# A change to a kernel

A Trainium2 kernel in Tile. Each change is traced through the code before it is run; then its result is given, and at the end why.

## The inputs

From the reference program:

~~~python
kernel_name = 'mk_cond_seq_d2_seqx_r2_6e005e'
~~~

The reference program's inputs, by name, type and shape:

~~~text
x: float32 [2, 2048, 512]
cond_1024: float32 [2, 512]
mask_BxSxSx11_ik0: int32 [2, 2048, 2048, 11]
L0_cond_Wq: float32 [512, 512]
L0_cond_bq: float32 [512]
L0_cond_Wk: float32 [512, 512]
L0_cond_bk: float32 [512]
L0_cond_Wv: float32 [512, 512]
L0_cond_bv: float32 [512]
L0_cond_Wo: float32 [512, 512]
L0_cond_bo: float32 [512]
L0_cond_Wln1: float32 [512, 1024]
L0_cond_bln1: float32 [1024]
L0_cond_Wln2: float32 [512, 1024]
L0_cond_bln2: float32 [1024]
L0_cond_W1: float32 [512, 2048]
L0_cond_b1: float32 [2048]
L0_cond_W2: float32 [2048, 512]
L0_cond_b2: float32 [512]
L1_cond_W_self: float32 [512, 1024]
L1_cond_b_self: float32 [512]
L1_cond_w_bias: float32 [11]
L1_cond_b_bias: float32 []
L1_cond_Wq: float32 [2, 512, 512]
L1_cond_bq: float32 [2, 512]
L1_cond_Wk: float32 [2, 512, 512]
L1_cond_bk: float32 [2, 512]
L1_cond_Wout: float32 [2, 16, 32, 512]
L1_cond_bout: float32 [2, 512]
~~~

## The kernel

This version passes the check below. Parts that the changes do not touch are left out, as marked.

~~~python
import math
from collections import deque
from contextlib import ExitStack, contextmanager
import concourse.bass as bass
import concourse.tile as tile
from concourse import mybir
from concourse.bass import ds, ts
from concourse.masks import make_identity
from concourse._compat import with_exitstack
F32 = mybir.dt.float32
F32R = mybir.dt.float32r
F16 = mybir.dt.float16
BF16 = mybir.dt.bfloat16
I32 = mybir.dt.int32
# ... lines 15 to 19 left out
P = 128
B, S, D = 2, 2048, 512
KC = D // P
H, HD = 16, 32
NG = H // 4
FF = 2048
NFC = FF // P
NT = S // P
TB = 512
NTB = S // TB
NU = NTB * NT // 2
VC = 1 + 2 * HD
# ... lines 32 to 37 left out
SCALE = 1.0 / math.sqrt(HD)
# ... lines 39 to 42 left out
EQ = 4
# ... lines 44 to 51 left out
        box, at = [], ap.offset
# ... lines 53 to 80 left out
        self.tile, self.writes, self.reads, self.all = tile, [], [], set()
        self.before = last.all if last is not None else ()
class Order:
    LATENCY = {"PE": dict(PE=0, ACT=230, DVE=290, POOL=270, SP=100),
# ... lines 85 to 89 left out
        self.tc, self.on, self.gate = tc, False, None
# ... lines 91 to 95 left out
    def add(self, engine, call, name, args, kw):
# ... lines 97 to 110 left out
        c, op.after = cost(engine, name, outs[0], ins, kw)
        op.cost += c
        op.kind = kind(engine, name, args, ins)
        def wait(other, read=False):
            if other is op:
                return
            if other.engine == engine and not other.after:
                late = self.LATENCY[engine][engine] if read else 0
            else:
                late = self.LATENCY[other.engine][engine] + other.after
# ... lines 121 to 155 left out
    def flush(self):
# ... lines 157 to 159 left out
        def ready(op):
            t = max((d.start + late + (d.wait if late else 0) for d, late in op.deps.items()),
# ... lines 162 to 174 left out
        while len(done) < len(self.ops):
# ... lines 176 to 191 left out
            if op.after:
                late = 0.0 if e == "SP" else 690.0
                begin = op.start + LAUNCH + late
                op.wait = max(0.0, self.data - begin)
                self.data = max(self.data, begin) + op.after - DONE - late
            done.append(op)
            for n in op.next:
# ... lines 199 to 202 left out
        for op in done:
# ... lines 204 to 207 left out
            op.calls = op.next = op.deps = None
# ... lines 209 to 214 left out
def kind(engine, name, args, ins):
    if engine == "PE":
        wide = ins[0].dtype not in (F16, BF16)
        return F32 if wide else SHORT if math.prod(c for _, c in args[0].ap[1:]) < 128 else HALF
    if engine == "ACT" and name == "activation":
        f = args[2]
        return None if f in (AF.Identity, AF.Relu, AF.Square) else f
    return None
def cost(engine, name, out, ins, kw):
# ... lines 224 to 227 left out
        after = math.prod(c for _, c in out.ap) * size / rate
# ... lines 229 to 241 left out
    fast = name in ("tensor_copy", "tensor_scalar", "memset") and not psum
    return 66 + (0.525 if fast else 1.05) * n_in + 60 * min(pointers, 2), 0.0
class Engine:
    def __init__(self, order, name, engine):
        self.order, self.name, self.engine = order, name, engine
    def __getattr__(self, name):
# ... lines 248 to 250 left out
        return lambda *args, **kw: self.order.add(self.name, call, name, args, kw)
# ... lines 252 to 257 left out
        slot = ring[i % len(ring)]
        t = self.pool.tile(shape, dtype, name=name, tag=slot)
        self.order.home[t.tensor.name] = slot
        return t
def places():
    w = lambda *ranges: [f"w{i}" for a, b in ranges for i in range(a, b)]
    h = lambda *ranges: [f"h{i}" for a, b in ranges for i in range(a, b)]
    el = [f"el{i}" for i in range(4)]
# ... lines 266 to 276 stand in the diff
        "wg": w((5, 7)), "x": w((7, 9)), "kf": ["h8"], "uf": ["l1"], "vf": ["vf0"], "qf": ["vf0"],
        "hf": ["vf0"],
        "m2": ["m2_0", "m2_1"], "m1": ["m1_0", "m1_1"], "tr": ["tr_0", "tr_1"],
        "rec": ["rec_0", "rec_1"], "mv": ["mv_0", "mv_1"], "rstd": ["rstd_0", "rstd_1"],
        "bn": ["bn_0", "bn_1"],
        "wo": [f"v{i}" for i in range(4)], "xr": ["vf0", "vf1"], "ob": ["h8", "h9"],
        "oo2": w((15, 17)), "x1_a": w((7, 9)), "ob_b": ["l9"], "oo2_b": ["v2"],
# ... lines 284 to 286 left out
        "x1": ["v0", "v1"], "hf_m": ["v3"], "wr": ["ab0", "ab1"] + el[2:4], "gf": el[0:2],
        "g2": ["eh2"], "b2": w((6, 7)), "res": el[2:4] + ["ab0", "ab1"],
# ... lines 289 to 293 left out
        "rwr": ["v3"], "gar": ["h2"], "gmx": ["mv_0", "mv_1"], "gsm": ["tr_0", "tr_1"], "o": el[2:4],
# ... lines 295 to 297 left out
def transformer_then_graph_attention(
    ctx, tc, x, condT, mask, Wq, bqC, Wk, bkC, Wv, bv, Wo, bo, Wln1, bln1C, Wln2, bln2C,
    W1, b1C, W2, b2, WselfN, WselfT, bselfC, brows, wbias, bbias, gWqN, gbqC, gWkT, gbkC,
    gWoutT, kmask, bdmask, out,
):
    nc = tc.nc
    const = ctx.enter_context(tc.tile_pool(name="const", bufs=1))
    dram = ctx.enter_context(tc.tile_pool(name="dram", bufs=1, space=DRAM))
    sb_pool = ctx.enter_context(tc.tile_pool(name="slots", bufs=1))
    ps_pool = ctx.enter_context(tc.tile_pool(name="banks", bufs=1, space=PSUM))
    ident = const.tile([P, P], F32, name="ident", tag="ident")
    make_identity(nc, ident)
    order = Order(tc)
    T, V, A, G, Q = (Engine(order, n, e) for n, e in (
        ("PE", nc.tensor), ("DVE", nc.vector), ("ACT", nc.scalar), ("POOL", nc.gpsimd),
# ... lines 313 to 319 stand in the diff
        return const.tile(shape, dtype, name=name, tag=name)
    def load(t, src):
        Q.dma_start(out=t, in_=src)
        return t
    def copy(eng, dst, src):
        if eng is A:
            A.copy(dst, src)
        elif eng is G:
            G.tensor_scalar(dst, src, 1.0, 0.0, ALU.mult, ALU.add)
        else:
            V.tensor_copy(dst, src)
    def split(hi, lo, src, eh, el):
        copy(eh, hi, src)
        el.tensor_tensor(lo, src, hi if hi.dtype == F16 else hi.bitcast(F32), ALU.subtract)
    def mm3(acc, lh, ll, rh, rl, start, stop):
        T.matmul(acc, lhsT=lh, rhs=rh, start=start, stop=False)
        T.matmul(acc, lhsT=lh, rhs=rl, start=False, stop=False)
        T.matmul(acc, lhsT=ll, rhs=rh, start=False, stop=stop)
    kpf = lambda w: w.rearrange("(k p) f -> p k f", p=P)
    eps = fixed([P, 1], "eps")
    G.memset(eps, EPS)
    mods = fixed([P, 2, 2 * KC, B], "mods")
    qb_c = fixed([P, B, KC, 2], "qb_c")
    gsum = fixed([P, B * NT], "gsum")
    x40 = fixed([P, KC, B, M], "x40")
    qk_dram = [[dram.tile([2, D, S], F16, name=f"qk_{b}_{w}", tag=f"qk_{b}_{w}")
                for w in range(2)] for b in range(B)]
    ud_dram = [dram.tile([2, D, S // 2], F16, name=f"ud_{b}", tag=f"ud_{b}") for b in range(B)]
    h_dram = [[dram.tile([2, KC, P, TB], F32, name=f"h_{b}_{tb}", tag=f"h_{b}_{tb}")
               for tb in range(NTB)] for b in range(B)]
    v_dram = [dram.tile([S, H * VC], F16, name=f"v_{b}", tag=f"v_{b}") for b in range(B)]
    o_dram = [[dram.tile([S, P], F32, name=f"o_{b}_{g}", tag=f"o_{b}_{g}")
               for g in range(NG)] for b in range(B)]
    x1_dram = [dram.tile([TB, D], F32, name=f"x1_{i}", tag=f"x1_{i}") for i in range(B * NTB)]
    x2_dram = [dram.tile([TB, D], F32, name=f"x2_{i}", tag=f"x2_{i}") for i in range(B * NTB)]
    lab_dram = [dram.tile([P, 4 * M], F32, name=f"lab_{i}", tag=f"lab_{i}") for i in range(B * NT)]
    w_dram = [[dram.tile([P, 2 * KC * P], F32, name=f"w_{n}_{g}", tag=f"w_{n}_{g}")
               for g in range(NG)] for n in range(2)]
    vmul_dram = dram.tile([1, D], F32, name="vmul_row", tag="vmul_row")
    cond_dram = dram.tile([B, D], F32, name="cond_row", tag="cond_row")
    row_dram = [dram.tile([P, 32], F16, name=f"row_{n}", tag=f"row_{n}") for n in range(4)]
    def load_x(b, tb, tag):
        return [load(sb(tag, [P, 2, D], F32, f"x_{b}_{tb}_{i}"),
                     x[b, tb * TB + i * TB // 2:tb * TB + (i + 1) * TB // 2, :]
                     .rearrange("(t p) f -> p t f", p=P)) for i in range(2)]
    order.on = True
    cond_t = load(fixed([P, KC, B], "cond_t"), condT)
    bln = [load(fixed([P, 2 * KC], f"bln{i}"), bc) for i, bc in enumerate((bln1C, bln2C))]
# ... lines 368 to 383 stand in the diff
            T.matmul(pm[:, 0:B], lhsT=w(k), rhs=cond_t[:, k, :], start=(k == 0),
                     stop=(k == KC - 1))
        yield
        V.tensor_scalar(mods[:, i, oc, :], pm[:, 0:B], bln[i][:, oc:oc + 1],
                        1.0 if oc < KC else 0.0, ALU.add, ALU.add)
        yield
    n_up = [0]
# ... lines 391 to 402 stand in the diff
    g_c = sb("g_c", [P, KC], F32, "g_c")
# ... lines 404 to 471 stand in the diff
            yield
        for g in range(1, NG):
            for n in range(2):
                store_weights(n, g, split_weights(n, g, "wg_b"))
                yield
    def statistics(src, n, name, mv=None, rs=None):
        mv = sb("mv", [P, n, 2], F32, f"mv_{name}") if mv is None else mv
        rs = sb("rstd", [P, n], F32, f"rs_{name}") if rs is None else rs
        for i in range(n):
            st = sb("bn", [P, 6], F32, f"st_{name}_{i}")
            V.bn_stats(st, src(i))
            V.bn_aggr(mv[:, i, :], st)
            yield mv, rs
        A.activation(rs, mv[:, :, 1], AF.Sqrt, bias=eps)
        V.reciprocal(rs, rs)
        yield mv, rs
    HOLD = "hold"
    def norm_block(ps, xt, ln, b, name, hi, lo, tag, stats=None, lows=(V, G)):
        if stats is None:
            for mv, rs in statistics(lambda t: xt[t // 2][:, t % 2, :], 4, name):
# ... lines 492 to 494 left out
        for t in range(4):
            r = xt[t // 2][:, t % 2, :]
            V.tensor_scalar(r, r, mv[:, t, 0:1], rs[:, t:t + 1], ALU.subtract, ALU.mult)
            if t % 2:
                yield
        for c in range(KC):
            pt = ps()
            for t in range(4):
                T.transpose(pt[:, ts(t, P)], xt[t // 2][:, t % 2, ts(c, P)], ident)
            hf = sb(tag, [P, TB], F32, f"hf_{name}_{c}")
            A.activation(hf, pt, AF.Identity, bias=mods[:, ln, KC + c, b:b + 1],
# ... lines 506 to 515 stand in the diff
        to[b, tb] = features(b, tb, tb % 2 if fast else 0, "")
        hi, lo = to[b, tb]
# ... lines 518 to 525 stand in the diff
            for v in range(2):
                Q.dma_start(out=to[b, tb][v][c].bitcast(F32), in_=h_dram[b][tb][v, c])
    def project(b, tb, ps, hi, lo, fast, groups=range(NG), values=True):
        side = deque()
        def aside():
            if side:
                side.popleft()()
        def product(operands):
            pp = ps()
            for k in range(KC):
                lh, ll, rh, rl = operands(k)
                for v, (a, c) in enumerate(((lh, rh), (lh, rl), (ll, rh))):
                    T.matmul(pp, lhsT=a, rhs=c, start=(k == 0 and v == 0),
# ... lines 539 to 542 left out
        def scaled(w, g, pp, tag):
            t = sb(tag, [P, TB], F32, f"{tag}_{b}_{tb}_{g}")
            A.activation(t, pp, AF.Identity, bias=bqk[:, w, g:g + 1], scale=qk_scale[:, w, g:g + 1])
            return t
        def finish_q(g, pp, dst):
            qf = scaled(0, g, pp, "qf")
            o2 = sb("qk2", [P, 2, TB], F16, f"q2_{b}_{tb}_{g}")
            def one():
                split(o2[:, 0, :], o2[:, 1, :], qf, V, V)
                Q.dma_start(out=dst, in_=o2)
            side.append(one)
        def finish_k(g, pp, dst):
            kf = scaled(1, g, pp, "kf_a" if fast else "kf")
            o2 = sb("qk2", [P, 2, TB], F16, f"k2_{b}_{tb}_{g}")
            uf = sb("uf", [P, TB // 2], F32, f"uf_{b}_{tb}_{g}")
            u2 = sb("u2", [P, 2, TB // 2], F16, f"u2_{b}_{tb}_{g}")
            def one():
                split(o2[:, 0, :], o2[:, 1, :], kf, V, V)
                Q.dma_start(out=dst, in_=o2)
            def two():
                (V if fast else G).tensor_tensor(uf, kf[:, TB // 2:TB], kf[:, 0:TB // 2],
                                                 ALU.subtract)
            def three():
                copy(V, u2[:, 0], uf)
            def four():
                (V if fast else G).tensor_tensor(u2[:, 1], uf, u2[:, 0], ALU.subtract)
                Q.dma_start(out=ud_dram[b][:, ts(g, P), ts(tb, TB // 2)]
                            .rearrange("v p t -> p v t"), in_=u2)
            side.extend((one, two, three, four))
        for g in groups:
            for w in range(2):
                if fast:
                    wg = w_first[w]
                else:
                    wg = sb("wg", [P, 2, KC, P], F32R, f"wg_{b}_{tb}_{g}_{w}")
                    Q.dma_start(out=wg.bitcast(F32).rearrange("p v k c -> p (v k c)"),
# ... lines 579 to 581 left out
                    yield
                dst = qk_dram[b][w][:, ts(g, P), ts(tb, TB)].rearrange("v p t -> p v t")
                (finish_k if w else finish_q)(g, pp, dst)
                yield
        def finish_v(t, vf):
            vs = sb("vs_a" if fast else "vs", [P, H, VC], F16, f"vs_{b}_{tb}_{t}")
            v3 = vf.rearrange("p (h d) -> p h d", d=HD)
            def high():
# ... lines 590 to 596 stand in the diff
            side.extend((high, low))
        for t in range(4 if values else 0):
            for pp in product(lambda k: (hi[k][:, ts(t, P)], lo[k][:, ts(t, P)],
                                         w_v[0][k // 2][:, k % 2, :],
                                         w_v[1][k // 2][:, k % 2, :])):
                yield
            vf = sb("vf", [P, D], F32, f"vf_{b}_{tb}_{t}")
            V.tensor_tensor(vf, pp, bv_b, ALU.add)
# ... lines 605 to 609 left out
    KS = 3 * HD + 2
# ... lines 611 to 613 left out
    def stacks(i):
        kst[i] = sb(f"w{9 + i}", [KS, 2, 2, TB], F16, f"kst_{i}")
        if i < 2:
            qst[i] = sb(f"w{12 + i}", [KS, 2, 2, TB], F16, f"qst_{i}")
        if i == 0:
            ust.append(sb("w14", [3 * HD, 2, 2, TB], F16, "ust"))
        ones = sb("ones", [2, TB], F16, f"ones_{i}")
        G.memset(ones, ONE)
        for j in range(2):
            for a in range(2):
                Q.dma_start(out=kst[i][3 * HD:KS, j, a], in_=ones)
    hl_p = [fixed([P, 32], f"hl_{i}", F16) for i in range(2)]
    for i in range(2):
        G.memset(hl_p[i], 0.0)
# ... lines 628 to 632 left out
    es, ehs, els = [], [], {}
    def put(dst, src, low):
        for v, part in enumerate((0, 1, 0) if low == 1 else (0, 0, 1)):
            Q.dma_start(out=dst[v * HD:(v + 1) * HD], in_=src[part])
    def load_queries(n, j):
        b, h = heads[n]
        put(qst[n % 2][:, j].rearrange("p a t -> p (a t)"),
            qk_dram[b][0][:, ts(h, HD), ts(j, 2 * TB)], 2)
    def load_keys(n, j):
        b, h = heads[n]
        put(kst[n % 3][:, j].rearrange("p a t -> p (a t)"),
            qk_dram[b][1][:, ts(h, HD), ts(j, 2 * TB)], 1)
    def load_differences(n, j, both=False):
        b, h = heads[n]
        t = slice(j * TB, (j + 1 + both) * TB)
        put(ust[0][:, n % 2].rearrange("p j t -> p (j t)")[:, t], ud_dram[b][:, ts(h, HD), t], 1)
    def load_values(b, g):
        va[b, g] = [sb("va" if i < 2 else "va_rest", [P, min(VT, NT - VT * i), 4 * VC], F16,
                       f"va_{b}_{g}_{i}") for i in range(-(-NT // VT))]
        for i, t in enumerate(va[b, g]):
            r = slice(VT * i * P, min(VT * i + VT, NT) * P)
            Q.dma_start(out=t, in_=v_dram[b][r, g * 4 * VC:(g + 1) * 4 * VC]
                        .rearrange("(t p) c -> p t c", p=P))
    def piece(m):
        return (0, *first[m]) if m < NU else (m // NU, m % NU // 2, m % 2)
    def pair_scores(m, c):
        n, t, half = piece(m)
        mxs[m, c] = bank(f"mx{c}", [P, TB], F32, f"mx{c}_{m}")
        T.matmul(mxs[m, c], lhsT=qst[n % 2][0:3 * HD, t // 8, t % 8 // 4, ts(t % 4, P)],
                 rhs=ust[0][:, n % 2, half] if c else kst[n % 3][0:3 * HD, half, :, 0:TB // 2],
                 start=True, stop=True)
    def magnitude(m):
        ab = sb("ab", [P, TB], F32, f"ab_{m}")
        A.activation(ab, mxs.pop((m, 1)), AF.Relu)
        mxs[m] = ab
    def largest(m):
        n, t, half = piece(m)
        if n not in m2s:
            m2s[n] = sb("m2", [P, NT, 2], F32, f"m2_{n}")
        sums = sb("sums", [P, TB], BF16, f"sums_{m}")
        V.tensor_tensor_reduce(out=sums, in0=mxs.pop((m, 0)), in1=mxs.pop(m), scale=1.0,
                               scalar=-3.4e38, op0=ALU.add, op1=ALU.max,
                               accum_out=m2s[n][:, t, half:half + 1])
    def largest_rows(n, j):
        m1 = sb("m1", [P, 8], F32, f"m1_{n}_{j}")
        V.tensor_reduce(m1, m2s[n][:, j * 8:(j + 1) * 8, :], AX.X, ALU.max)
        V.tensor_scalar(m1, m1, -1.0 / ONE, TOP / ONE, ALU.mult, ALU.add)
        hl = hl_p[j]
        V.tensor_copy(hl[:, 0:8], m1)
        V.tensor_tensor(hl[:, 8:16], m1, hl[:, 0:8], ALU.subtract)
        tr = sb("tr", [P, 32], F16, f"tr_{n}_{j}")
        V.transpose(tr, hl)
        rd = row_dram[n % 2 * 2 + j]
        Q.dma_start(out=rd, in_=tr)
        Q.dma_start(out=qst[n % 2][3 * HD:KS, j].rearrange("v i t -> v (i t)")
                    .rearrange("v (j a c) -> v j a c", a=4, c=32),
                    in_=rd.rearrange("(a v j) c -> v j a c", a=4, v=4)[0:2])
    def scores(i):
        n, qb, kt = i // (2 * NU), i // 2 % NU // 8, i % 16
        sts[i] = bank("st", [P, TB], F32, f"st_{i}")
        T.matmul(sts[i], lhsT=kst[n % 3][:, kt // 8, kt % 8 // 4, ts(kt % 4, P)],
# ... lines 694 to 696 left out
    def exponents(i):
        u = i // 2
        gates[u] = A.activation(es[u // EQ % 3][:, u % EQ, ts(i % 2, TB)], sts.pop(i), AF.Exp,
                                scale=SCALE)
    def high_parts(i):
        G.dma_start(out=ehs[i % 3], in_=es[i % 3])
    def low_parts(u):
        e, eh = es[u // EQ % 3][:, u % EQ], ehs[u // EQ % 3][:, u % EQ]
        el = els[u] = sb("el", [P, 2 * TB], F16, f"el_{u}")
        cd = shares(u)
        G.tensor_tensor(el[:, cd:], e[:, cd:], eh[:, cd:], ALU.subtract)
        V.tensor_tensor(el[:, 0:cd], e[:, 0:cd], eh[:, 0:cd], ALU.subtract)
    def weigh(u):
# ... lines 710 to 712 left out
        eh, el = ehs[u // EQ % 3][:, u % EQ], els.pop(u)
        if kp == 0:
            avs[0] = bank("av", [P, 4, VC], F32, f"av_{n}_{qb}")
        av = avs[0]
        with order.together("PE"):
            for a in range(2):
                kt = 2 * kp + a
                v = va[b, g][kt // VT][:, kt % VT, hh * VC:(hh + 1) * VC]
                for q in range(4):
                    qs = slice(a * TB + q * P, a * TB + (q + 1) * P)
                    T.matmul(av[:, q, :], lhsT=eh[:, qs], rhs=v,
                             start=(kp == 0 and a == 0 and q == 0), stop=False,
                             skip_group_check=True)
                    T.matmul(av[:, q, 0:1 + HD], lhsT=el[:, qs], rhs=v[:, 0:1 + HD],
# ... lines 727 to 730 left out
        o = sb("os", [P, 4, HD], F32, f"os_{n}_{qb}")
        V.tensor_reduce(o, av[:, :, 1:VC].rearrange("p q (v d) -> p q d v", v=2), AX.X, ALU.add)
        rec = sb("rec", [P, 4], F32, f"rec_{n}_{qb}")
        V.reciprocal(rec, av[:, :, 0])
        V.tensor_tensor(o, o, rec.unsqueeze(2).to_broadcast([P, 4, HD]), ALU.mult)
        Q.dma_start(
            out=o_dram[b][g][ts(qb, TB), ts(hh, HD)].rearrange("(t p) f -> p t f", p=P), in_=o)
    def loads(u):
        n, i = u // NU, u % NU
        if n + 2 < len(heads):
            if i == 9:
                load_differences(n + 2, 0, both=True)
            if i in (1, 5):
                load_keys(n + 2, i // 4)
            if i in (15, 31):
                load_queries(n + 2, i // 16)
        if n % 4 == 3 and n + 1 < len(heads) and i == 1:
            b, h = heads[n + 1]
            load_values(b, h // 4)
    class Background:
        def __init__(self, steps):
            self.steps, self.pace, self.due, self.n = steps, 0.0, 0.0, 0
        def step(self):
            self.due += self.pace
            while self.due >= 1:
                self.due -= 1
                self.n += 1
                next(self.steps, None)
        def rest(self):
            left = sum(1 for _ in self.steps)
            print("steps", self.n, "left", left)
    def attend(n, work=None):
        for u in range(n * NU, (n + 1) * NU):
            i, m = u % NU, u + NU
            for a in range(2):
                exponents(2 * u + a)
                if 2 * u + a + 3 < 2 * N:
# ... lines 768 to 784 stand in the diff
                low_parts(u - LOW)
            if u >= WEIGH:
                weigh(u - WEIGH)
            if m < N and i in (NU // 2 - 1, NU - 1):
                largest_rows(n + 1, i // (NU // 2))
            loads(u)
            if work is not None:
                order.gate = gates.get(u - 2)
                work.step()
                order.gate = None
    wo = {}
    def output_weights():
# ... lines 797 to 803 stand in the diff
    def output(ps, b, groups, bo_b, tail=""):
        ng = len(groups)
        def loaded(t):
            i, r = b * NTB + t // 4, ts(t % 4, P)
            ob = sb("ob" + tail, [P, ng, P], F32, f"ob_{b}_{groups[0]}_{t}")
            for k, g in enumerate(groups):
                Q.dma_start(out=ob[:, k, :], in_=o_dram[b][g][ts(t, P), :])
            xr = sb("xr", [P, D], F32, f"xr_{b}_{groups[0]}_{t}")
            Q.dma_start(out=xr, in_=x[b, ts(t, P), :] if 0 in groups else x1_dram[i][r, :])
# ... lines 813 to 815 left out
        for t in range(NT):
            i, r = b * NTB + t // 4, ts(t % 4, P)
            ob, xr = new
            pt = ps()
            for k in range(ng):
                T.transpose(pt[:, ts(k, P)], ob[:, k, :], ident)
            if 0 in groups:
                G.tensor_tensor(xr, xr, bo_b, ALU.add)
            pv = pt[:, 0:ng * P].rearrange("p (g t) -> p g t", g=ng)
            o2 = sb("oo2" + tail, [P, 2, ng, P], F32R, f"oo2_{b}_{groups[0]}_{t}")
            A.copy(o2[:, 0], pv)
            V.tensor_tensor(o2[:, 1], pv, o2[:, 0].bitcast(F32), ALU.subtract)
            if t + 1 < NT:
                new = loaded(t + 1)
            yield
            pp = ps()
            for k in range(ng):
                w = wo[groups[k]]
# ... lines 834 to 836 left out
            V.tensor_tensor(xr, pp, xr, ALU.add)
            Q.dma_start(out=x1_dram[i][r, :], in_=xr)
            yield
    def later_setup(ps):
        for oc in range(2 * KC):
            w = load(sb("ob", [P, KC, P], F32, f"wln2_{oc}"), kpf(Wln2)[:, :, ts(oc, P)])
            yield
            yield from modulation(1, oc, lambda k: w[:, k, :], ps())
        bself_c = load(fixed([P, KC], "bself_c"), bselfC)
        for b in range(B):
            G.tensor_copy(qb_c[:, b, :, 1], bself_c)
        for fc in range(KC):
            w = load(sb("ob", [P, KC, P], F32, f"wsq_{fc}"), kpf(WselfT[D:2 * D])[:, :, ts(fc, P)])
            yield
            pq = ps()
            for k in range(KC):
                T.matmul(pq[:, 0:B], lhsT=w[:, k, :], rhs=cond_t[:, k, :], start=(k == 0),
# ... lines 854 to 856 left out
        for b in range(B):
            pr = ps()
            for fc in range(KC):
                T.matmul(pr[0:2, ts(fc, P)], lhsT=qb_c[:, b, fc, :], rhs=ident, start=True,
                         stop=True)
            row = sb("xr", [1, D], F32, f"cond_row_{b}")
            V.tensor_copy(row, pr[0:1, :])
            Q.dma_start(out=cond_dram[b:b + 1], in_=row)
            yield
    h2 = {}
    def second_norm(ps, i, xtag, tag):
        xt = [load(sb(xtag, [P, 2, D], F32, f"x1_{i}_{j}"),
# ... lines 869 to 872 left out
        def new(to, name):
            to.append(sb(name, [P, TB], F32R, f"{name}_{i}_{len(to)}"))
            return to[-1]
        yield from norm_block(ps, xt, 1, i // NTB, f"m{i}", lambda c: new(hi, "gh"),
                              lambda c: new(lo, "gl"), tag, lows=(V, V))
    h1 = {}
    first = [(t, a) for t0 in (0, NT // 2) for a in range(2) for t in range(t0, t0 + NT // 2)]
    def first_largest(m):
        pair_scores(m, 1)
# ... lines 882 to 891 stand in the diff
                for other in others:
                    next(other, None)
        for other in others:
# ... lines 895 to 928 stand in the diff
        for tb in range(NTB):
            reload(b, tb, h1, f"_{groups[0]}")
            yield
            yield from project(b, tb, misc, *h1.pop((b, tb)), False, groups, False)
    mv1, rs1 = fixed([P, NT, 2], "mv_all"), fixed([P, NT], "rs_all")
    def second_statistics():
        for tb in range(NTB):
            xt = load_x(1, tb, "x")
            yield
            for i in range(4):
                st = sb("bn", [P, 6], F32, f"st_b_{tb}_{i}")
                V.bn_stats(st, xt[i // 2][:, i % 2, :])
                V.bn_aggr(mv1[:, tb * 4 + i, :], st)
                yield
    def second_batch():
        A.activation(rs1, mv1[:, :, 1], AF.Sqrt, bias=eps)
        V.reciprocal(rs1, rs1)
        for tb in range(NTB):
            xt = load_x(1, tb, "x")
            yield
            yield from first_norm(1, tb, misc, xt, False, h1,
                                  (mv1[:, tb * 4:tb * 4 + 4], rs1[:, tb * 4:tb * 4 + 4]))
            yield from project(1, tb, misc, *h1.pop((1, tb)), False, (0,))
    def to_half():
        yield from rest_of(0, (1,))
        others = second_statistics()
        for i, _ in enumerate(rest_of(0, (2, 3))):
            yield
            if i % 6 == 5:
                next(others, None)
        for _ in others:
            pass
        yield from second_batch()
    def from_half():
        yield from later_setup(misc)
        yield from output_weights()
        bo_b = from_half.bo_b = load(sb("bo", [P, D], F32, "bo_b"), bo.partition_broadcast(P))
        yield from output(misc, 0, range(NG), bo_b)
        yield from second_norm(misc, 0, "x1_a", "hf")
# ... lines 968 to 970 left out
    works = {0: to_half, 14: past_half, 21: from_half, 28: lambda: output(misc, 1, range(NG - 1), from_half.bo_b)}
# ... lines 972 to 978 left out
    high_parts(N // EQ - 1)
# ... lines 980 to 984 left out
    def ps_h():
        n_up[0] += 1
        return bank("ph", [P, TB], F32, f"ph_{n_up[0]}")
    po = [bank(n, [P, TB], F32, f"po_{n}") for n in ("s0", "s1", "s2", "x0")]
# ... lines 989 to 991 left out
    def mlp_weights():
        n = 0
        for j in range(NFC // 2):
            if j < 4:
                w1 = [weight([P, KC, 2 * P], f"w1_{v}_{j}") for v in range(2)]
                w2 = [weight([P, 2, D], f"w2_{v}_{j}") for v in range(2)]
            else:
                if j == 4:
                    t = [sb("w8", [P, 2, KC * 2 * P], F32R, f"w{i}_{j}") for i in (1, 2)]
# ... lines 1001 to 1003 left out
                w1 = [t[0][:, v].rearrange("p (k f) -> p k f", k=KC) for v in range(2)]
                w2 = [t[1][:, v].rearrange("p (a f) -> p a f", a=2) for v in range(2)]
            for to, w in ((w1h, w1[0]), (w1l, w1[1]), (w2h, w2[0]), (w2l, w2[1])):
                to.append(w)
            for a in range(2):
                k2 = slice(2 * a, 2 * a + 2)
                for h_, l_, src in (
                        (w1h[j][:, k2, :], w1l[j][:, k2, :], kpf(W1)[:, k2, ts(j, 2 * P)]),
# ... lines 1012 to 1195 left out
                    t = sb("w8", [P, 2, NB, HM], F32R, "gq_1_2")
# ... lines 1197 to 1213 left out
                t = sb("w8", [RC, 2, 2, D], F32R, "gv_1")
# ... lines 1215 to 1228 left out
    for i in range(B * NTB):
        hi, lo = h2.pop(i)
        nxt = second_norm(misc, i + 1, "x1", "hf_m") if i + 1 < B * NTB else None
        held = None
        gs = {}
# ... lines 1234 to 1308 left out
        Q.dma_start(out=rows[0:1, b, :], in_=cond_dram[b:b + 1])
        Q.dma_start(out=rows[1:4, b, :], in_=brows)
# ... lines 1311 to 1320 left out
        Q.dma_start(out=oo.rearrange("p o d m -> p (o d m)"), in_=lab_dram[i])
# ... lines 1322 to 1372 left out
        T.matmul(pp, lhsT=ga, rhs=rwr[:, b, :], start=False, stop=False)
# ... lines 1374 to 1381 left out
        Q.dma_start(out=out[b, ts(t, P), :], in_=o)
# ... lines 1383 to 1391 left out
def kernel(**inputs):
# ... lines 1393 to 1398 left out
    cols = lambda a: np.ascontiguousarray(a.reshape(-1, P).T)
# ... lines 1400 to 1435 left out
~~~

## The check

Each version is built for the chip and then run in the instruction-level simulator with its race detector on. The run must end, and the outputs must be finite and agree with the reference within bounds. A version can fail by a data race, a semaphore race, a deadlock, NaN or inf, wrong values, a read of memory that it has not written, or a refusal by the build. The simulator fills memory that was never written with NaN and refuses most reads of bytes that still belong to an earlier tile. Tile gives a tile its slot at its first write; tiles of one tag take their slots in the order in which the code first writes them, while other ready work may be reordered; a deadlock over slots is found when the kernel is built.

## Change 1, to the kernel above

~~~diff
--- before.py
+++ after.py
@@ -266,11 +266,11 @@
     q = [f"q{i}" for i in range(3)]
     plan = {
         "raw": q, "wv": [f"v{i}" for i in range(4)], "wg_a": w((5, 7)),
-        "wg_b": w((0, 2)), "x_a": w((7, 9), (2, 4)), "vs_a": ["w4", "eh2"],
+        "wg_b": ["w1"], "x_a": w((7, 9), (2, 4)), "vs_a": ["w4", "eh2", "w0"],
         "hf_a": ["el0", "el1"], "kf_a": ["h8", "el3"], "hh0": h((0, 4)), "hl0": h((4, 8)),
         "hh1": ["eh0"], "hl1": ["eh1"], "ones": ["el2"],
         "squares": ["l0"], "g_c": ["l1"], "g_b": ["l2"], "w2": ["vf0", "ab0", "el0", "el1"],
-        "bnd": ["h9"], "mag": ["el3"], "part": ["w10"],
+        "bnd": ["h9"], "mag": ["el3"], "part": ["eh2"], "mod_row": ["w9"],
         "va": w((2, 4), (0, 2)), "va_rest": ["l2", "l3"], "el": el,
         "ab": ["ab0", "ab1"], "sums": ["l0"], "os": ["l4", "l5"],
         "vs": w((4, 5)), "bv": ["vf1"], "bo": w((6, 7)), "qk2": w((15, 17)), "u2": ["h9"],
@@ -313,7 +313,7 @@
         ("SP", nc.sync)))
     sb = Slots(order, sb_pool, places())
     bank = Slots(order, ps_pool, {
-        "up": ["s0", "s1", "s2", "av", "misc"], "st": ["s0", "s1", "s2"], "mx0": ["x0", "x1"],
+        "up": ["s0", "s1", "s2", "av", "misc"], "late": ["av", "misc"], "st": ["s0", "s1", "s2"], "mx0": ["x0", "x1"],
         "mx1": ["x2"], "ph": ["x1", "x2", "av"], "gs": ["misc", "s0", "s1"], "gp": ["s2", "x0"],
         "pg": ["x1", "x2", "av"]})
     def fixed(shape, name, dtype=F32):
@@ -368,16 +368,23 @@
     bqk = fixed([P, 2, KC], "bqk")
     for i, src in enumerate((bqC, bkC)):
         load(bqk[:, i], src)
-    x_next = load_x(0, 0, "x_a")
-    def raw(name, *srcs):
-        t = sb("raw", [P, len(srcs) * KC, D], F32, name)
-        for i, src in enumerate(srcs):
-            load(t[:, i * KC:(i + 1) * KC], kpf(src))
-        return [[t[:, i * KC + 2 * a:i * KC + 2 * a + 2] for a in range(2)]
-                for i in range(len(srcs))]
-    w_ln = raw("w_ln", Wln1[:, 0:D], Wln1[:, D:2 * D])
-    w_raw = raw("w_qk", Wq, Wk) + raw("w_v", Wv)
+    x_first = [load_x(0, 0, "x_a")]
+    w_ln = sb("raw", [P, KC, 2, D], F32, "w_ln")
+    for k in range(KC):
+        load(w_ln[:, k], Wln1[ts(k, P), :].rearrange("p (h f) -> p h f", h=2))
+    w_qk = sb("raw", [P, 2 * KC * D], F32, "w_qk")
+    w_qk = [w_qk[:, 0:2 * KC * P].rearrange("p (n k f) -> p n k f", n=2, k=KC),
+            w_qk[:, 2 * KC * P:].rearrange("p (n k f) -> p n k f", n=2, k=KC)]
+    def load_qk(i, cols):
+        for n, src in enumerate((Wq, Wk)):
+            load(w_qk[i][:, n], kpf(src)[:, :, cols])
+    def raw_qk(g):
+        return w_qk[0] if g == 0 else w_qk[1][:, :, :, ts(g - 1, P)]
+    load_qk(0, slice(0, P))
+    w_vr = load(sb("raw", [P, KC, D], F32, "w_v"), kpf(Wv))
     bv_b = load(sb("bv", [P, D], F32, "bv_b"), bv.partition_broadcast(P))
+    x_first.append(load_x(0, 1, "x_a"))
+    load_qk(1, slice(P, D))
     b1_c = load(fixed([P, NFC], "b1_c"), b1C)
     def modulation(i, oc, w, pm):
         for k in range(KC):
@@ -391,12 +398,27 @@
     def up():
         n_up[0] += 1
         return bank("up", [P, TB], F32, f"up_{n_up[0]}")
+    def late():
+        n_up[0] += 1
+        return bank("late", [P, TB], F32, f"late_{n_up[0]}")
     def misc():
         n_up[0] += 1
         return bank("misc", [P, TB], F32, f"misc_{n_up[0]}")
+    pr = [up() for _ in range(2)]
+    for k in range(KC):
+        for i in range(2):
+            T.matmul(pr[i][0:B, :], lhsT=cond_t[:, k, :], rhs=w_ln[:, k, i, :], start=(k == 0),
+                     stop=(k == KC - 1))
+    mod_row = sb("mod_row", [B, 2, D], F32, "mod_row")
+    A.copy(mod_row[:, 0], pr[0][0:B, :])
+    V.tensor_copy(mod_row[:, 1], pr[1][0:B, :])
+    pm = up()
     for oc in range(2 * KC):
-        for _ in modulation(0, oc, lambda k: w_ln[oc // KC][k // 2][:, k % 2, ts(oc % KC, P)], up()):
-            pass
+        T.transpose(pm[:, oc * B:(oc + 1) * B], mod_row[:, oc // KC, ts(oc % KC, P)],
+                    ident[0:B, 0:B])
+    V.tensor_tensor(mods[:, 0], pm[:, 0:2 * KC * B].rearrange("p (o b) -> p o b", b=B),
+                    bln[0].unsqueeze(2).to_broadcast([P, 2 * KC, B]), ALU.add)
+    V.tensor_scalar(mods[:, 0, 0:KC], mods[:, 0, 0:KC], 1.0, None, ALU.add)
     squares = sb("squares", [P, 2 * KC * B], F32, "squares")
     V.tensor_tensor(squares, mods[:, 0].rearrange("p o b -> p (o b)"),
                     mods[:, 0].rearrange("p o b -> p (o b)"), ALU.mult)
@@ -404,68 +426,72 @@
     V.tensor_reduce(g_c, squares.rearrange("p (u k b) -> p k u b", u=2, b=B), AX.XY, ALU.add)
     g_b = sb("g_b", [P, KC, P], BF16, "g_b")
     V.tensor_copy(g_b, g_c.unsqueeze(2).to_broadcast([P, KC, P]))
-    def squared(n, i):
-        w2 = sb("w2", [P, 2, D], BF16, f"w2_{n}_{i}")
-        A.activation(w2, w_raw[n][i], AF.Square)
-        return w2
     qk_scale = fixed([P, 2, KC], "qk_scale")
     bnd_c = fixed([P, 2, KC], "bnd_c")
     mag_c = fixed([P, 2, KC], "mag_c")
     V.scalar_tensor_tensor(mag_c, bqk, -1.0, bqk, ALU.mult, ALU.max)
-    bound = up()
-    for n in range(2):
-        w2 = [squared(n, i) for i in range(2)]
-        for g in range(NG):
-            for k in range(KC):
-                T.matmul(bound[:, n * KC + g:n * KC + g + 1], lhsT=w2[k // 2][:, k % 2, ts(g, P)],
-                         rhs=g_b[:, k, 0:1], start=(k == 0), stop=(k == KC - 1))
-    A.activation(bnd_c, bound[:, 0:2 * KC].rearrange("p (n g) -> p n g", n=2), AF.Sqrt, scale=1024.0)
-    V.tensor_tensor(bnd_c, bnd_c, mag_c, ALU.add)
-    V.tensor_scalar(bnd_c, bnd_c, 2.0 ** -40, None, ALU.max)
-    V.reciprocal(mag_c[:, 0], bnd_c[:, 0])
-    V.tensor_tensor(mag_c[:, 0], mag_c[:, 0], bnd_c[:, 1], ALU.mult)
-    A.activation(mag_c[:, 1], mag_c[:, 0], AF.Sqrt)
-    V.tensor_scalar(qk_scale[:, 0].bitcast(I32), mag_c[:, 1].bitcast(I32), 0x7F800000, None,
-                    ALU.bitwise_and)
-    V.tensor_scalar(bnd_c[:, 0].bitcast(I32), mag_c[:, 1].bitcast(I32), 0x7F800000, 0x7F800000,
-                    ALU.bitwise_xor, ALU.bitwise_and)
-    V.tensor_scalar(qk_scale[:, 1], bnd_c[:, 0], 0.5, None, ALU.mult)
-    V.tensor_tensor(bqk, bqk, qk_scale, ALU.mult)
-    bound = up()
-    for i in range(2):
-        w2 = squared(2, i)
-        for k in range(2):
-            T.matmul(bound, lhsT=g_b[:, 2 * i + k, :], rhs=w2[:, k, :], start=(i + k == 0),
-                     stop=(i + k == 2))
-    bnd = sb("bnd", [P, D], F32, "bnd")
-    A.activation(bnd, bound, AF.Sqrt, scale=1024.0)
-    mag = sb("mag", [P, D], F32, "mag")
-    V.scalar_tensor_tensor(mag, bv_b, -1.0, bv_b, ALU.mult, ALU.max)
-    V.tensor_tensor(bnd, bnd, mag, ALU.add)
-    V.tensor_scalar(bnd, bnd, 2.0 ** -40, None, ALU.max)
-    part = sb("part", [P, 2, D], I32, "part")
-    V.tensor_scalar(part[:, 0], bnd.bitcast(I32), 0x7F800000, None, ALU.bitwise_and)
-    V.tensor_scalar(part[:, 1], bnd.bitcast(I32), 0x7F800000, 0x7F800000, ALU.bitwise_xor,
-                    ALU.bitwise_and)
-    V.tensor_scalar(mag, part[:, 0].bitcast(F32), 2.0 ** -14, None, ALU.mult)
-    Q.dma_start(out=vmul_dram, in_=mag[0:1])
-    vmul = load(fixed([P, KC], "vmul"), vmul_dram.rearrange("o (g p) -> p (o g)", p=P))
-    V.tensor_scalar(bnd, part[:, 1].bitcast(F32), 2.0 ** 13, None, ALU.mult)
-    V.tensor_tensor(bv_b, bv_b, bnd, ALU.mult)
-    for i in range(2):
-        V.tensor_tensor(w_raw[2][i], w_raw[2][i], bnd.unsqueeze(1).to_broadcast([P, 2, D]), ALU.mult)
+    def balance(g0, g1):
+        bound = up()
+        for g in range(g0, g1):
+            w2 = sb("w2", [P, 2, KC, P], BF16, f"w2_{g}")
+            A.activation(w2, raw_qk(g), AF.Square)
+            for n in range(2):
+                for k in range(KC):
+                    T.matmul(bound[:, n * KC + g:n * KC + g + 1], lhsT=w2[:, n, k, :],
+                             rhs=g_b[:, k, 0:1], start=(k == 0), stop=(k == KC - 1))
+        gs = slice(g0, g1)
+        bnd, mag = bnd_c[:, :, gs], mag_c[:, :, gs]
+        A.activation(bnd, bound[:, 0:2 * KC].rearrange("p (n g) -> p n g", n=2)[:, :, gs], AF.Sqrt,
+                     scale=1024.0)
+        V.tensor_tensor(bnd, bnd, mag, ALU.add)
+        V.tensor_scalar(bnd, bnd, 2.0 ** -40, None, ALU.max)
+        V.reciprocal(mag[:, 0], bnd[:, 0])
+        V.tensor_tensor(mag[:, 0], mag[:, 0], bnd[:, 1], ALU.mult)
+        A.activation(mag[:, 1], mag[:, 0], AF.Sqrt)
+        V.tensor_scalar(qk_scale[:, 0, gs].bitcast(I32), mag[:, 1].bitcast(I32), 0x7F800000, None,
+                        ALU.bitwise_and)
+        V.tensor_scalar(bnd[:, 0].bitcast(I32), mag[:, 1].bitcast(I32), 0x7F800000, 0x7F800000,
+                        ALU.bitwise_xor, ALU.bitwise_and)
+        V.tensor_scalar(qk_scale[:, 1, gs], bnd[:, 0], 0.5, None, ALU.mult)
+        V.tensor_tensor(bqk[:, :, gs], bqk[:, :, gs], qk_scale[:, :, gs], ALU.mult)
     def split_weights(n, g, tag):
         t = sb(tag, [P, 2, KC, P], F32R, f"w{n}_{g}")
         for i in range(2):
             k2 = slice(2 * i, 2 * i + 2)
-            split(t[:, 0, k2], t[:, 1, k2], w_raw[n][i][:, :, ts(g, P)], A, G)
+            split(t[:, 0, k2], t[:, 1, k2], raw_qk(g)[:, n, k2], A, V if g == 0 and n else G)
         return t
     def store_weights(n, g, t):
         Q.dma_start(out=w_dram[n][g], in_=t.bitcast(F32).rearrange("p v k c -> p (v k c)"))
     w_first = [split_weights(n, 0, "wg_a") for n in range(2)]
-    w_v = [[sb("wv", [P, 2, D], F32R, f"wv_{v}_{i}") for i in range(2)] for v in range(2)]
-    for k in range(KC):
-        split(w_v[0][k // 2][:, k % 2], w_v[1][k // 2][:, k % 2], w_raw[2][k // 2][:, k % 2], A, G)
+    w_v, vmul = [], []
+    def value_weights():
+        bound = up()
+        for i in range(2):
+            w2 = sb("w2", [P, 2, D], BF16, f"w2_v{i}")
+            A.activation(w2, w_vr[:, 2 * i:2 * i + 2], AF.Square)
+            for k in range(2):
+                T.matmul(bound, lhsT=g_b[:, 2 * i + k, :], rhs=w2[:, k, :], start=(i + k == 0),
+                         stop=(i + k == 2))
+        bnd = sb("bnd", [P, D], F32, "bnd")
+        A.activation(bnd, bound, AF.Sqrt, scale=1024.0)
+        mag = sb("mag", [P, D], F32, "mag")
+        V.scalar_tensor_tensor(mag, bv_b, -1.0, bv_b, ALU.mult, ALU.max)
+        V.tensor_tensor(bnd, bnd, mag, ALU.add)
+        V.tensor_scalar(bnd, bnd, 2.0 ** -40, None, ALU.max)
+        part = sb("part", [P, 2, D], I32, "part")
+        V.tensor_scalar(part[:, 0], bnd.bitcast(I32), 0x7F800000, None, ALU.bitwise_and)
+        V.tensor_scalar(part[:, 1], bnd.bitcast(I32), 0x7F800000, 0x7F800000, ALU.bitwise_xor,
+                        ALU.bitwise_and)
+        V.tensor_scalar(mag, part[:, 0].bitcast(F32), 2.0 ** -14, None, ALU.mult)
+        Q.dma_start(out=vmul_dram, in_=mag[0:1])
+        vmul.append(load(fixed([P, KC], "vmul"), vmul_dram.rearrange("o (g p) -> p (o g)", p=P)))
+        V.tensor_scalar(bnd, part[:, 1].bitcast(F32), 2.0 ** 13, None, ALU.mult)
+        V.tensor_tensor(bv_b, bv_b, bnd, ALU.mult)
+        for v in range(2):
+            w_v.append([sb("wv", [P, 2, D], F32R, f"wv_{v}_{i}") for i in range(2)])
+        for k in range(KC):
+            V.tensor_tensor(w_vr[:, k], w_vr[:, k], bnd, ALU.mult)
+            split(w_v[0][k // 2][:, k % 2], w_v[1][k // 2][:, k % 2], w_vr[:, k], A, G)
     def later_weights():
         for n in range(2):
             store_weights(n, 0, w_first[n])
@@ -506,10 +532,11 @@
                          scale=mods[:, ln, c, b:b + 1])
             split(hi(c), lo(c), hf, V, lows[c % 2])
             yield HOLD if c == 0 else None
+    whole = []
     def features(b, tb, p, name):
         if p:
-            f = [sb(f"h{v}1", [P, KC, TB], F32R, f"h{v}_{b}_{tb}") for v in "hl"]
-            return [[t[:, c] for c in range(KC)] for t in f]
+            whole[:] = [sb(f"h{v}1", [P, KC, TB], F32R, f"h{v}_{b}_{tb}") for v in "hl"]
+            return [[t[:, c] for c in range(KC)] for t in whole]
         return [[sb(f"h{v}{p}", [P, TB], F32R, f"h{v}_{b}_{tb}_{c}{name}") for c in range(KC)]
                 for v in "hl"]
     def first_norm(b, tb, ps, xt, fast, to, stats=None):
@@ -518,8 +545,11 @@
         yield from norm_block(ps, xt, 0, b, f"a{b}_{tb}", lambda c: hi[c], lambda c: lo[c],
                               "hf_a" if fast else "hf", stats)
         for v in range(2):
-            for c in range(KC):
-                Q.dma_start(out=h_dram[b][tb][v, c], in_=to[b, tb][v][c].bitcast(F32))
+            if fast and tb % 2:
+                Q.dma_start(out=h_dram[b][tb][v].rearrange("c p t -> p c t"), in_=whole[v].bitcast(F32))
+            else:
+                for c in range(KC):
+                    Q.dma_start(out=h_dram[b][tb][v, c], in_=to[b, tb][v][c].bitcast(F32))
     def reload(b, tb, to, name):
         to[b, tb] = features(b, tb, 0, name)
         for c in range(KC):
@@ -590,7 +620,7 @@
                 copy(A, vs[:, :, 1:1 + HD], v3)
                 G.memset(vs[:, :, 0:1], 1.0)
             def low():
-                (V if fast else G).tensor_tensor(vs[:, :, 1 + HD:VC], v3, vs[:, :, 1:1 + HD],
+                G.tensor_tensor(vs[:, :, 1 + HD:VC], v3, vs[:, :, 1:1 + HD],
                                                  ALU.subtract)
                 Q.dma_start(out=v_dram[b][tb * TB + t * P:tb * TB + (t + 1) * P, :],
                             in_=vs.rearrange("p h c -> p (h c)"))
@@ -768,17 +798,10 @@
                     scores(2 * u + a + 3)
             if m < N:
                 magnitude(m)
-                if u < NT // 2:
-                    largest(m)
-                    first_largest(NT + 2 * u)
-                    first_largest(NT + 2 * u + 1)
-                elif u == NT // 2:
-                    largest_rows(0, 1)
                 if m + 1 < N:
                     pair_scores(m + 1, 1)
                     pair_scores(m + 1, 0)
-                if u >= NT // 2:
-                    largest(m)
+                largest(m)
             if u % EQ == 0 and u:
                 high_parts(u // EQ - 1)
             if u >= LOW:
@@ -797,7 +820,7 @@
         for g in range(NG):
             t = wo[g] = sb("wo", [P, 2, D], F32R, f"wo_{g}")
             r = load(sb("xr", [P, D], F32, f"wo_raw_{g}"), Wo[ts(g, P), :])
-            G.tensor_scalar(r, r, vmul[:, g:g + 1], None, ALU.mult)
+            G.tensor_scalar(r, r, vmul[0][:, g:g + 1], None, ALU.mult)
             yield
             split(t[:, 0], t[:, 1], r, A, V)
             yield
@@ -882,10 +905,9 @@
         pair_scores(m, 0)
         magnitude(m)
         largest(m)
-    def early(j):
-        for n in range(2):
-            for f in (load_differences, load_queries, load_keys):
-                f(n, j)
+    def early(n, j):
+        for f in (load_differences, load_queries, load_keys):
+            f(n, j)
     def beside(work, others, every):
         for i, _ in enumerate(work):
             if i % every == every - 1:
@@ -895,34 +917,46 @@
             for _ in other:
                 pass
     def norm(tb):
-        return first_norm(0, tb, up, load_x(0, tb, "x_a"), True, h1)
-    def some(tb, groups, values):
-        return project(0, tb, up, *h1[0, tb], True, groups, values)
-    beside(first_norm(0, 0, up, x_next, True, h1), (), 1)
+        xt = x_first[tb] if tb < 2 else load_x(0, tb, "x_a")
+        return first_norm(0, tb, up, xt, True, h1)
+    def some(tb, groups, values, ps=up):
+        return project(0, tb, ps, *h1[0, tb], True, groups, values)
+    beside(norm(0), (), 1)
+    balance(0, 1)
+    n1 = norm(1)
+    for _ in range(7):
+        next(n1)
+    value_weights()
+    beside(some(0, (0,), False), (n1,), 2)
+    for i in range(2):
+        stacks(i)
+    beside(some(1, (0,), False), (), 1)
+    early(0, 0)
     weights = later_weights()
-    for tb in range(NTB):
-        beside(some(tb, (0,), False), (), 1)
-        if tb == 0:
-            for i in range(2):
-                stacks(i)
-        if tb % 2:
-            early(tb // 2)
-        beside(some(tb, (), True), (norm(tb + 1),) if tb + 1 < NTB else (), 2)
-        for _ in range(2):
-            next(weights, None)
-        if tb == 2:
-            for m in range(NT // 2):
-                first_largest(m)
+    beside(some(0, (), True), (), 1)
+    beside(some(1, (), True), (norm(2),), 4)
+    balance(1, NG)
+    beside(some(2, (0,), False), (norm(3), weights), 2)
+    for m in range(NT // 2):
+        first_largest(m)
+    beside(some(3, (0,), False), (), 1)
+    early(0, 1)
+    for j in range(2):
+        early(1, j)
     stacks(2)
-    load_values(0, 0)
-    for m in range(NT // 2, NT):
-        first_largest(m)
-    largest_rows(0, 0)
+    for j in range(2):
+        for m in range(NT // 2 if j == 0 else NT, NT + j * NT):
+            first_largest(m)
+        largest_rows(0, j)
     for i in range(3):
         es.append(sb(f"q{i}", [P, EQ, 2 * TB], F32, f"e_{i}"))
-        ehs.append(sb(f"eh{i}", [P, EQ, 2 * TB], F16, f"eh_{i}"))
     for i in range(3):
         scores(i)
+    beside(some(2, (), True, late), (), 1)
+    beside(some(3, (), True, late), (), 1)
+    load_values(0, 0)
+    for i in range(3):
+        ehs.append(sb(f"eh{i}", [P, EQ, 2 * TB], F16, f"eh_{i}"))
     for c in range(2):
         pair_scores(NU, 1 - c)
     def rest_of(b, groups):
~~~

### Trace

1. Hunks in order.
- Plan: `wg_b` becomes `["w1"]`; `vs_a` gains `w0`; `part` moves to `eh2`; `mod_row` goes on `w9`.
- Banks: `late` is added on `av`, `misc`.
- Modulation: two wide matmul groups, a copy to `mod_row`, eight transposes into one bank `pm`.
- Balance: split into `balance(g0, g1)`; `value_weights()` fills `w_v` and `vmul`, now lists.
- `features`/`first_norm`: one DMA per whole tile for odd fast blocks.
- `low()` always uses G.
- `attend`: the `first_largest` calls leave.
- `vmul[0]` in `output_weights`.
- `early(n, j)` and the prologue are reordered.

2. Raw tiles. `w_ln` is [P,4,2,512] F32, 16384 bytes; `w_qk` is 2\*4\*512 F32, also 16384; `w_v` is 8192. The old `w_ln` was [P,8,512], 16384, and `e_i` is [P,4,1024] F32, 16384. No slot grows. `w_qk[1]` starts at element 2\*4\*128 = 1024 and has 3072 = 2\*4\*384, matching `load_qk(1, slice(P, D))`. `raw_qk(3)` takes `ts(2, P)`, columns 256..383 there, which are source columns 384..511. Correct.

3. Modulation. `w_ln[:, k]` receives rows k of Wln1 as (h f), so index i is the half. `pr[i][0:B, :]` is [2,512] F32, one whole bank each; the i groups interleave over k. Would one start flag clear the other's bits? The two `up()` calls take s0 and s1, and the zero region in the Trainium skill (PSUM) is one bank, so each group keeps its own bits. `pm` is s2: the transpose takes [2,128] with `ident[0:B, 0:B]` to [128,2] at columns 2\*oc. Each is complete alone, and only bits are cleared by a later one, not data. Columns 0..15 are all written before the read. The bias comes from `bln[0]` broadcast over b, then 1.0 goes onto oc 0..3. This equals the `1.0 if oc < KC` in `modulation`. `mods[:, 1]` is not read by `squares`.

4. `mod_row` on w9: [2,2,512] F32 is 4096 bytes; `kst_0` there is 2\*2\*512\*2 = 4096. Its last read (transpose) precedes `stacks(0)` in the code. Closed.

5. `balance(0, 1)`: w2_0 on vf0, [P,2,4,128] BF16, 2048 bytes as before. Columns 0 and 4 of `bound` are written, and the read `[:, :, gs]` with 0:1 takes exactly those. `balance(1, NG)` writes 1,2,3 and 5,6,7 in a fresh bank and reads exactly them. Could column groups damage each other? For each g, n the four k matmuls finish before the next start, so no partial sum is open. `mag_c` is formed over all groups before any scaling of `bqk`, so the second call takes unscaled biases. `bqk[:, :, gs]` scales each group once. Group 0 is read by `scaled` only after `balance(0, 1)`. Groups 1..3 are first needed in `rest_of`, much later.

6. `norm(1)` is advanced seven times before `value_weights()`. Statistics gives four yields plus one and the t loop gives two, if the omitted lines forward them one for one. So the channel loop has not started. Even were it entered, each step writes and reads its `hf` before its yield, so w2_v1 on el0 does not fall inside an open `hf_a`.

7. `value_weights`: w2_v0 on ab0, w2_v1 on el0; `bnd` h9, `mag` el3, `part` eh2 (4096 bytes against 8192 for `eh_2`). All precede `kf_a` on el3, `u2` on h9 and `vs_a` on eh2. The start flag is on i+k==0 only, stop on 2 only. `w_vr[:, k]` is scaled, then split, per k. `w_v` is filled before the first values project, and `vmul` before `vmul[0]`. Bound to unprinted uses of `w_raw` or `vmul`: those lines are not shown.

8. Feature buffers. h1[0,0] is h0..h7, read by `some(0, (0,))` and `some(0, (), True)`. `norm(2)` rewrites them beside `some(1, (), True)`, which reads eh0/eh1. `norm(3)` rewrites eh0/eh1 beside `some(2, (0,))`, which reads h0..h7. h1[0,1] was last read one phase earlier. `some(3, (), True, late)` reads eh0/eh1 before the `ehs` tiles are made. Does `whole` change between features and its DMA? Only `norm(3)` replaces it, after `norm(1)` is exhausted; even blocks skip it. The DMA maps "c p t -> p c t" onto [P,4,512], the same bytes as the four old ones.

9. x slots: x_a ring w7,w8 then w2,w3. Block 2 goes to w7,w8 after `norm(0)`; block 3 to w2,w3 after `norm(1)`. `load_values` then takes w2,w3 after `norm(3)`.

10. w0 and w1. The sixteen `vs` tiles rotate w4, eh2, w0; index 14 is the last on w0, 15 on w4. `load_values` and `ehs` come after. `later_weights` uses w1 one tile at a time, each split and stored before the next, and is exhausted by `beside(some(2, ...))`. Its reads of q1 end before `exponents` writes `e_1`; g_b on l2 ends with `balance(1, NG)`, before any `va_rest`.

11. Ring pressure on `up`, five banks: could `beside` turn a whole ring while `pp` is open? With every=2, four k steps let in about three norm steps, at most one bank each; weights take none. Exact yields of `product` are omitted, but five norm steps would be needed to turn the ring. No cycle appears.

12. Scores. `first[0..7]` are t 0..7, half 0: they read qst[0] j=0, kst[0] j=0 and ust half 0, all from `early(0, 0)`, after blocks 0 and 1 were projected. m=8..15 is half 1, and 16..31 needs queries j=1: `early(0, 1)` precedes both. `largest_rows(0, 0)` needs m 0..15; `largest_rows(0, 1)` needs 16..31, and the ranges (8,16) and (16,32) cover them. `scores(0)` reads rows 96..97 of qst[0] written by these and the ones written by `stacks(0)`.

13. After `scores(0..2)` s0..s2 stay held until `exponents`. The values projects must avoid them: `late` is av and misc only, and the first `weigh` takes av afterwards. `pair_scores(NU, ...)` needs head 1, loaded by `early(1, 0)` and `early(1, 1)`.

14. `attend`: m = u+32. `magnitude(m)` frees x2; `pair_scores(m+1, 1)` takes x2, `pair_scores(m+1, 0)` takes the other of x0/x1, then `largest(m)` reads the first. Two banks are enough, and that order is the old one for u >= 8.

15. `low()` on G reads `vf` and `vs`, both SBUF, so GpSimd is legal. Every moved tile is written before its reader.

16. Nothing found leads to a failure. The riskiest access is the held s0..s2 during the late values projects, closed by `"late": ["av", "misc"]`; next is eh2 shared by `part`, `vs_a` and `ehs`, closed by writing `ehs` last of the three. The residue is slot order under the omitted scheduler. The forecast is a pass.

Verdict before the run: it passes the check (chance of passing: 82 in 100).

### Result

The version passed the check.

## Why change 1 passed

A near version deadlocked:

~~~text
DeadlockException: Deadlock detected!
Tile wg_0_0_1_0_516 (needed by I-11374, InstDMACopy from kernel.py::205) is waiting for a slot of tag 'w5' of pool 'slots' (bufs=1); all of that tag's slots are held by w0_0_186.
Tile wg_0_0_1_1_612 (needed by I-11438, InstDMACopy from kernel.py::205) is waiting for a slot of tag 'w6' of pool 'slots' (bufs=1); all of that tag's slots are held by w1_0_187.
Tile part_250 (needed by I-10747, InstTensorScalarPtr from kernel.py::205) is waiting for a slot of tag 'w10' of pool 'slots' (bufs=1); all of that tag's slots are held by kst_1_242.
[cut]
~~~

From that version to this one (the hunks that bear on the fault; 11 others are left out):

~~~diff
--- before.py
+++ after.py
@@ -267,9 +267,9 @@
     plan = {
         "raw": q, "wv": [f"v{i}" for i in range(4)], "wg_a": w((5, 7)),
-        "wg_b": w((0, 2)), "x_a": w((7, 9), (2, 4)), "vs_a": ["w4", "eh2"],
+        "wg_b": ["w1"], "x_a": w((7, 9), (2, 4)), "vs_a": ["w4", "eh2", "w0"],
         "hf_a": ["el0", "el1"], "kf_a": ["h8", "el3"], "hh0": h((0, 4)), "hl0": h((4, 8)),
         "hh1": ["eh0"], "hl1": ["eh1"], "ones": ["el2"],
         "squares": ["l0"], "g_c": ["l1"], "g_b": ["l2"], "w2": ["vf0", "ab0", "el0", "el1"],
-        "bnd": ["h9"], "mag": ["el3"], "part": ["w10"], "mod_row": ["w9"],
+        "bnd": ["h9"], "mag": ["el3"], "part": ["eh2"], "mod_row": ["w9"],
         "va": w((2, 4), (0, 2)), "va_rest": ["l2", "l3"], "el": el,
         "ab": ["ab0", "ab1"], "sums": ["l0"], "os": ["l4", "l5"],
@@ -917,35 +920,42 @@
         xt = x_first[tb] if tb < 2 else load_x(0, tb, "x_a")
         return first_norm(0, tb, up, xt, True, h1)
-    def some(tb, groups, values):
-        return project(0, tb, up, *h1[0, tb], True, groups, values)
+    def some(tb, groups, values, ps=up):
+        return project(0, tb, ps, *h1[0, tb], True, groups, values)
     beside(norm(0), (), 1)
     balance(0, 1)
-    beside(some(0, (0,), False), (norm(1),), 2)
+    n1 = norm(1)
+    for _ in range(7):
+        next(n1)
+    value_weights()
+    beside(some(0, (0,), False), (n1,), 2)
     for i in range(2):
         stacks(i)
-    value_weights()
     beside(some(1, (0,), False), (), 1)
-    early(0)
-    balance(1, NG)
+    early(0, 0)
     weights = later_weights()
     beside(some(0, (), True), (), 1)
-    beside(some(1, (), True), (norm(2), weights), 4)
-    beside(some(2, (0,), False), (norm(3),), 2)
+    beside(some(1, (), True), (norm(2),), 4)
+    balance(1, NG)
+    beside(some(2, (0,), False), (norm(3), weights), 2)
     for m in range(NT // 2):
         first_largest(m)
     beside(some(3, (0,), False), (), 1)
-    early(1)
+    early(0, 1)
+    for j in range(2):
+        early(1, j)
     stacks(2)
-    beside(some(2, (), True), (), 1)
-    beside(some(3, (), True), (), 1)
-    load_values(0, 0)
-    for m in range(NT // 2, NT):
-        first_largest(m)
-    largest_rows(0, 0)
+    for j in range(2):
+        for m in range(NT // 2 if j == 0 else NT, NT + j * NT):
+            first_largest(m)
+        largest_rows(0, j)
     for i in range(3):
         es.append(sb(f"q{i}", [P, EQ, 2 * TB], F32, f"e_{i}"))
-        ehs.append(sb(f"eh{i}", [P, EQ, 2 * TB], F16, f"eh_{i}"))
     for i in range(3):
         scores(i)
+    beside(some(2, (), True, late), (), 1)
+    beside(some(3, (), True, late), (), 1)
+    load_values(0, 0)
+    for i in range(3):
+        ehs.append(sb(f"eh{i}", [P, EQ, 2 * TB], F16, f"eh_{i}"))
     for c in range(2):
         pair_scores(NU, 1 - c)
~~~

The place that could most easily have broken is the slot of `part`. Settled by the code and the message: Tile gives a slot at the first write, and a tile whose slot is held waits for the holder's last reader.

In the near version `"part": ["w10"]` shares its slot with `kst_1`, which is `sb(f"w{9 + i}", ...)` for i = 1. There `stacks(i)` ran for i = 0 and 1 before `value_weights()`, so `kst_1` was written first. The message says so: `part_250` waits for 'w10', held by `kst_1_242`. `kst_1` is read by the scores of head 1. Those do not take the values, but they come later in the code, behind most of the `weigh` calls of head 0, which need the values and so the weights that `value_weights()` makes through `part`. The waits of `wg_0_0_1_0_516` on `w0_0_186` and of `wg_0_0_1_1_612` on `w1_0_187` are likely consequences: the first weights are read until block 3 is projected, behind the stall. The message is cut, so the full cycle is not shown.

This version puts `"part": ["eh2"]` and calls `value_weights()` before the `stacks(i)` loop. On eh2, `part` comes before the `vs_a` tiles, and `ehs` is written after them. Either edit alone appears to remove the w10 wait (not run). In the kernel before the change, `part` was also on w10, but it was written in the setup, ahead of every `stacks` call.

On a chip. No chip run of this version is shown, and a pass in the simulator leaves that open.

The trace in hindsight. The forecast was right. Step 7 decided it: "All precede `kf_a` on el3, `u2` on h9 and `vs_a` on eh2" closes the new slot of `part`, and step 10 places `ehs` after the `vs` tiles. The trace did not name the w10 clash with `kst_1` that the move avoids, and step 16 ranked the `late` banks first instead. Step 6 rested on left-out lines of `norm_block`, step 11 on left-out yields of `product`, and step 7 left unprinted uses of `w_raw` and `vmul` open. The result settles these doubts, and the slot order under the left-out scheduler, for the build and this simulator run only.

To carry over. When setup work is moved later in a Tile kernel, list each temporary's slot tag and check that no long-lived tile of the same one-slot tag (`bufs=1`) is first written ahead of it while its readers depend on that temporary.
